# A change to a kernel

A Trainium2 kernel in raw Bass. Each change is traced through the code before it is run; then its result is given, and at the end why.

## The inputs

The reference program's inputs, by name, type and shape:

~~~text
x: float32 [3125, 128]
src: int32 [103125]
dst: int32 [103125]
edge_attr_32: float32 [103125, 32]
L0_gnn_W_msg: float32 [128, 128]
L0_gnn_b_msg: float32 [128]
L0_gnn_W_att: float32 [256, 1]
L0_gnn_b_att: float32 [1]
L0_gnn_W_ih: float32 [384, 128]
L0_gnn_b_ih: float32 [384]
L0_gnn_W_hh: float32 [384, 128]
L0_gnn_b_hh: float32 [384]
L0_gnn_gamma: float32 [128]
L0_gnn_beta: float32 [128]
L2_gnn_W_self: float32 [128, 128]
L2_gnn_b_self: float32 [128]
L2_gnn_W1: float32 [128, 128]
L2_gnn_gamma1: float32 [128]
L2_gnn_beta1: float32 [128]
L2_gnn_rm1: float32 [128]
L2_gnn_rv1: float32 [128]
L2_gnn_W2: float32 [128, 128]
L2_gnn_gamma2: float32 [128]
L2_gnn_beta2: float32 [128]
L2_gnn_rm2: float32 [128]
L2_gnn_rv2: float32 [128]
L3_gnn_W_l: float32 [128, 128]
L3_gnn_W_r: float32 [128, 128]
L3_gnn_W_e: float32 [32, 128]
L3_gnn_att: float32 [8, 16]
L3_gnn_bias: float32 [128]
L3_gnn_ln1_g: float32 [128]
L3_gnn_ln1_b: float32 [128]
L3_gnn_ln2_g: float32 [128]
L3_gnn_ln2_b: float32 [128]
L3_gnn_W1: float32 [128, 256]
L3_gnn_b1: float32 [256]
L3_gnn_W2: float32 [256, 128]
L3_gnn_b2: float32 [128]
~~~

## The kernel

This version passes the check below. Parts that the changes do not touch are left out, as marked.

~~~python
from contextlib import ExitStack
import concourse.bass as bass
from concourse import mybir
F32 = mybir.dt.float32
F16 = mybir.dt.float16
BF16 = mybir.dt.bfloat16
I32 = mybir.dt.int32
I16 = mybir.dt.int16
ALU = mybir.AluOpType
ACT = mybir.ActivationFunctionType
AX = mybir.AxisListType
ENGINE = mybir.EngineType
P = 128
D = 128
HEADS = 8
CH = D // HEADS
ROW = HEADS * (CH + 1)
# ... lines 18 to 29 left out
class Shapes:
    def __init__(self, n_nodes, n_edges):
        self.n = n_nodes
        self.nb = -(-n_nodes // P)
        self.last = n_nodes - (self.nb - 1) * P
# ... lines 35 to 38 left out
        assert self.tiles % 2 == 0
# ... lines 40 to 43 left out
        assert self.cut <= 512 and self.nc <= 16384 and self.nb * self.w <= SLOT
# ... lines 45 to 47 left out
        assert self.csteps <= 2048
        self.strides = -(-self.csteps // STRIDE)
        self.groups = -(-(self.pairs + self.nb - 1) // 2)
        self.padded = -(-self.groups // 16) * 16
    def rows(self, b):
        return P if b < self.nb - 1 else self.last
# ... lines 54 to 56 left out
    def up(self, step=1):
        self.n += step
        return self.sem, step
    def at(self, value):
        return self.base + value
class Net:
    def __init__(self, nc, ctx, s, io, out):
        self.nc, self.ctx, self.s, self.io, self.out = nc, ctx, s, io, out
        self.psum = ctx.enter_context(nc.psum_tensor("psum", [P, 8, 512], F32))
# ... lines 66 to 69 left out
    def sb(self, scope, name, shape, dt=F32, side="left"):
        self.names += 1
        return scope.enter_context(self.nc.sbuf_tensor(f"{name}_{self.names}", shape, dt, side=side))
    def dram(self, name, shape, dt=F32):
        return self.nc.dram_tensor(name, shape, dt, kind="Internal").ap()
    def flag(self, name, gathers=False):
        if self.free[gathers]:
            sem, base = self.free[gathers].pop()
        else:
            self.names += 1
            sem, base = self.ctx.enter_context(self.nc.semaphore(f"{name}_{self.names}")), 0
        self.held.append((gathers, Signal(sem, base)))
        return self.held[-1][1]
    def stage_over(self):
        for gathers, x in self.held:
            self.free[gathers].append((x.sem, x.base + x.n))
# ... lines 86 to 88 left out
    def values(self, engine, row, lo, hi, top):
        _, values = self.nc.values_load_multi_w_load_instructions(
            row[:, lo:hi], engines=[engine], min_val=0, max_val=top,
            skip_runtime_bounds_check_because="the tables are clamped to this range on the chip")
        return list(values)
class Registers:
    def __init__(self, k, engine, row, n, top, at_once=8):
        self.k, self.engine, self.row, self.n, self.top, self.at_once = k, engine, row, n, top, at_once
        self.ready = {}
        self.fill(0)
    def fill(self, i):
        if i < self.n:
            hi = min(self.n, i + self.at_once)
            self.ready.update(zip(range(i, hi), self.k.values(self.engine, self.row, i, hi, self.top)))
    def at(self, i):
        if i % self.at_once == 0:
            self.fill(i + self.at_once)
        return self.ready.pop(i)
    def take(self, i):
        self.fill(i + self.at_once)
        return [self.ready.pop(j) for j in range(i, min(i + self.at_once, self.n))]
class Path:
    def __init__(self, k, scope, name, last, every, src_table, dst_table, shift, windows, nsteps):
        self.k, self.last, self.every, self.src_table, self.dst_table = k, last, every, src_table, dst_table
        self.shift, self.windows = shift, windows
        self.tiles, self.width = last.shape[0] // every, src_table.shape[1]
# ... lines 115 to 129 left out
    def sync(self, e):
        io = self.k.io
        e.dma_start(self.win[:, :, :].rearrange("p t v -> p (t v)"), self.last.partition_broadcast(P)).then_inc(*self.loaded.up(16))
        e.dma_start(self.tile_no[:, :], io["c_tile_no"][0:self.tiles].partition_broadcast(P)).then_inc(*self.loaded.up(16))
# ... lines 134 to 158 left out
    def gpsimd(self, e):
        for c in range(self.nch):
            e.wait_ge(self.indexed.sem, self.indexed.at(c + 1))
            for to, table in ((self.src, self.src_table), (self.dst, self.dst_table)):
                e.indirect_dma_start(
                    to[:, c, :], None, table, bass.IndirectOffsetOnAxis(ap=self.index[:, c:c + 1], axis=0)).then_inc(*self.fetched.up(16))
class CountTables:
# ... lines 166 to 177 left out
    def stage(self, scope):
        k, s, n = self.k, self.k.s, self.k.s.csteps
        self.kb = -(-s.tiles // P)
        self.last = s.tiles - (self.kb - 1) * P
        self.cuts = [(lo, min(n, lo + 397)) for lo in range(0, n, 397)]
# ... lines 183 to 193 left out
        self.before = sb("before", [P, kb, n], F16)
# ... lines 195 to 198 left out
        self.fill, self.early = sb("c_fill", [1, s.strides], I32), sb("c_early", [1, s.strides])
# ... lines 200 to 208 left out
    def sync(self, e):
        io, kb, last, tiles = self.k.io, self.kb, self.last, self.k.s.tiles
        full = (kb - 1) * P
        e.dma_start(self.tile_no[:, :], io["c_tile_no"].partition_broadcast(P)).then_inc(*self.numbers_here.up(16))
        e.dma_start(self.step[:, :], io["c_step"]).then_inc(*self.numbers_here.up(16))
        e.wait_ge(self.blank.sem, self.blank.at(2))
        for rows, of, here in ((self.dst, io["dst_rows"], self.dst_here), (self.src, io["src_rows"], self.src_here)):
            for j in range(2):
                e.dma_start(rows[:, j, 0:kb - 1, :],
                                    of[j:j + full, :].rearrange("(b p) e -> p b e", p=P)).then_inc(*here.up(16))
                e.dma_start(rows[0:last, j, kb - 1, :], of[j + full:j + tiles, :]).then_inc(*here.up(16))
        e.dma_start(self.iota[:, :], io["c_iota"].partition_broadcast(P)).then_inc(*self.tables_here.up(16))
        e.dma_start(self.far[:, :], io["c_far"].partition_broadcast(P)).then_inc(*self.tables_here.up(16))
    def vector(self, e):
# ... lines 223 to 234 left out
        assert s.w == 5
# ... lines 236 to 256 left out
        for j, (what, op) in enumerate(((P - 1, ALU.bitwise_and), (7, ALU.logical_shift_right))):
# ... lines 258 to 269 left out
        for to, of in ((self.lows, self.iota), (self.keys, self.far)):
            e.tensor_copy(to[:, :, :], of[:, :].rearrange("p (n o) -> p n o", o=1)
                               .to_broadcast([P, of.shape[1], 2])).then_inc(*v.up())
        for c, (lo, hi) in enumerate(self.cuts):
# ... lines 274 to 289 left out
        e.wait_ge(self.emptied.sem, self.emptied.at(len(self.cuts)))
        self.places(e)
    def places(self, e):
        s, v = self.k.s, self.v
        assert STRIDE * PAIRS == 32 and SLOT == 128
# ... lines 295 to 298 left out
        e.tensor_scalar(self.fill[:, :], self.window[:, ::STRIDE], 3, None, ALU.logical_shift_right).then_inc(*v.up())
# ... lines 300 to 303 left out
        for to, more in ((self.clear, 1), (self.pair, PAIRS - 1)):
            e.tensor_scalar(to[:, :], self.fill[:, :], float(more), None, ALU.add).then_inc(*v.up())
        e.tensor_scalar(self.early[:, :], self.fill[:, :], 1.0, float(wide * (s.fills - 1)),
# ... lines 307 to 311 left out
        e.scalar_tensor_tensor(self.early[:, :], self.fill[:, :], float(wide), self.early[:, :],
# ... lines 313 to 319 left out
    def tensor(self, e):
# ... lines 321 to 323 left out
        for c, (lo, hi) in enumerate(self.cuts):
# ... lines 325 to 328 left out
            for q, parts in ((0, (0,)), (1, (1,)), (2, (2, 3)), (3, ())):
# ... lines 330 to 332 left out
                for i, (b, rows) in enumerate(terms):
                    deep = P if b < kb - 1 else self.last
                    last = e.matmul(bank[at + q][0:rows.shape[1], 0:few], rows[0:deep, :],
                                    self.before[0:deep, b, lo:hi], start=i == 0, stop=i == len(terms) - 1)
                last.then_inc(*self.summed.up())
        e.wait_ge(self.emptied.sem, self.emptied.at(len(self.cuts)))
        e.wait_ge(self.lows_kept.sem, self.lows_kept.at(len(self.cuts)))
    def scalar(self, e):
        for c, (lo, hi) in enumerate(self.cuts):
            e.wait_ge(self.summed.sem, self.summed.at(4 * c + 1))
            e.activation(self.low[:, lo:hi], self.k.bank[4 * (c % 2)][:, 0:hi - lo], ACT.Copy).then_inc(*self.lows_kept.up())
def tables(k, c):
# ... lines 345 to 349 left out
    with ExitStack() as scope:
# ... lines 351 to 353 left out
        groups = Path(k, scope, "e", io["dst_last"], 2, src_pairs, dst_pairs, 7, s.nb, 2 * s.padded)
        en = groups.nch
# ... lines 356 to 359 left out
        k.e_new = [k.dram(x, (s.padded, 2 * wide), BF16) for x in ("e_new_before", "e_new_behind")]
# ... lines 361 to 366 left out
        e_first = sb("first", [P, en])
# ... lines 368 to 375 left out
        rel_rows, *new_rows = (x.rearrange("g (k e) -> (g k) e", k=2) for x in (k.e_rel_rows, *k.e_new))
# ... lines 377 to 388 left out
        turns.append((rowf[:, :], pair[:, :, :].rearrange("p a c -> p (a c)")))
        early = len(turns)
        turns.append((rows3[:, :], trio[:, :, :].rearrange("p a c -> p (a c)")))
# ... lines 392 to 398 left out
        with k.nc.Block() as block:
            @block.vector
            def _(e):
                e.memset(k.eps[:, :], EPS).then_inc(*v.up())
                groups.vector(e, v)
                c.vector(e)
                e.memset(guard[:, :], -5.0).then_inc(*ends_ready.up())
                e.tensor_scalar(e_first[:, :], groups.window[:, :], float(P), None, ALU.mult).then_inc(*v.up())
                e.wait_ge(groups.fetched.sem, groups.fetched.at(32 * en))
                e.tensor_copy(e_dst[:, :, :], groups.dst[:, :, :]).then_inc(*v.up())
                t = v.n
                e.wait_ge(v.sem, v.at(t))
                e.tensor_copy(srcf[:, :, :], groups.src[:, :, :]).then_inc(*v.up())
# ... lines 412 to 414 left out
                e.tensor_copy(pair[:, 0, :], groups.tile[:, :]).then_inc(*v.up())
                e.tensor_copy(pair[:, 1, :], groups.window[:, :]).then_inc(*v.up())
# ... lines 417 to 421 left out
                for j, at in enumerate((0, wide - 1)):
                    e.scalar_tensor_tensor(ends[:, j, :], groups.window[:, :], 1024.0, key[:, :, at],
# ... lines 424 to 435 left out
                for j, at in enumerate((0, wide - 1)):
# ... lines 437 to 443 left out
            def _(e):
                c.tensor(e)
                e.wait_ge(ident_here.sem, ident_here.at(16))
                for i, (_, what) in enumerate(turns):
# ... lines 448 to 457 left out
            def _(e):
                c.gpsimd(e)
                groups.gpsimd(e)
# ... lines 461 to 464 left out
            def _(e):
                groups.sync(e)
# ... lines 467 to 492 left out
def count_matrix(k, c, counts, room):
# ... lines 494 to 498 left out
    with ExitStack() as scope:
# ... lines 500 to 507 left out
        with k.nc.Block() as block:
            @block.vector
            def _(e):
                e.memset(none[:, :], 0.0).then_inc(*consts.up())
                for q in range(chunks):
# ... lines 513 to 515 left out
                    for to, table, of in ((lows, c.lows, c.low), (keys, c.keys, c.key)):
                        wide_of = to.shape[3]
                        of_step = of[:, lo:lo + few].rearrange("p (n o i) -> p n o i", o=1, i=2)
                        every = table[:, :, :].rearrange("p (o v) i -> p o v i", o=1)
                        e.tensor_tensor(
                            to[:, q % ring, 0:few // 2, :, :], every.to_broadcast([P, few // 2, wide_of, 2]),
                            of_step.to_broadcast([P, few // 2, wide_of, 2]), ALU.is_equal).then_inc(*hots.up())
            @block.tensor
            def _(e):
# ... lines 525 to 529 left out
                for i in range(BANKS):
                    e.matmul(k.bank[i], none[:, 0:P], none[:, :], start=True, stop=True, skip_group_check=True)
                    last = clear(k.bank[i][:, 511:512])
                last.then_inc(*cleared.up())
                for j in range(s.strides):
# ... lines 535 to 540 left out
                    two = k.psum[:, bass.ds(2 * ahead, 2), :]
                    for i in range(2):
                        clear(two[:, i, 511:512])
                    if j % per == 0:
                        e.wait_ge(hots.sem, hots.at(2 * (j // per) + 2))
                    for i in range(j * STRIDE, min(s.csteps, (j + 1) * STRIDE)):
# ... lines 547 to 549 left out
                        last = e.matmul(flat[:, bass.ds(at, cols)], lows[hot], keys[hot], start=False, stop=True,
                                        skip_group_check=True)
                    last.then_inc(*counted.up())
            @block.scalar
            def _(e):
# ... lines 555 to 572 left out
                for fill in range(s.fills - 2, s.fills):
                    e.wait_ge(copied.sem, copied.at(copied.n))
                    pair = 2 * (fill % PAIRS)
                    few = min(STRIDE, s.windows - fill * STRIDE)
                    read_out(k.psum[:, pair:pair + 2, :],
                                       slice(fill * wide, fill * wide + few * w), few).then_inc(*copied.up())
# ... lines 579 to 614 left out
def load_nodes(k, e, to, loaded):
    s, full = k.s, (k.s.nb - 1) * P
    e.dma_start(to[:, 0:s.nb - 1, :], k.io["x"][0:full, :].rearrange("(b l) f -> l b f", l=P)).then_inc(*loaded.up(16))
    e.dma_start(to[0:s.last, s.nb - 1, :], k.io["x"][full:s.n, :]).then_inc(*loaded.up(16))
def layer0_sums(k, x_out, nodes, ht, counts):
# ... lines 620 to 624 left out
    with ExitStack() as scope:
# ... lines 626 to 638 left out
        with k.nc.Block() as block:
            @block.sync
            def _(e):
                e.wait_ge(padded.sem, padded.at(1))
                load_nodes(k, e, nodes, loaded)
                for to, what in ((w_msg[:, 0:D], io["L0_gnn_W_msg"]), (w_msg[:, D:D + 1], io["L0_gnn_W_att"][0:D, :]),
                                 (w_dst[:, :], io["L0_gnn_W_att"][D:2 * D, :]),
                                 (b_msg[:, :], io["L0_gnn_b_msg"].partition_broadcast(P)),
                                 (b_att[:, :], io["L0_gnn_b_att"].partition_broadcast(P))):
                    e.dma_start(to, what).then_inc(*loaded.up(16))
            @block.vector
            def _(e):
# ... lines 651 to 661 left out
                for n in range(s.nb * parts):
                    i, c = divmod(n, parts)
# ... lines 664 to 670 left out
            def _(e):
# ... lines 672 to 679 left out
                for n in range(s.nb * parts):
                    i, c = divmod(n, parts)
# ... lines 682 to 686 left out
            def _(e):
# ... lines 688 to 700 left out
                for c in range(8):
                    e.matmul(k.bank[c][:, 0:cut], w_dst[:, 0:1].to_broadcast([P, P]),
                                       ht[:, c * cut:(c + 1) * cut], start=True, stop=True).then_inc(*spread.up())
                e.wait_ge(kept.sem, kept.at(8))
                for n in range(s.nb * parts):
                    i, c = divmod(n, parts)
# ... lines 707 to 712 left out
def layer0_gates(k, x_out, nodes, ht):
    s, io, cut = k.s, k.io, k.s.cut
    agg = x_out[:, :, :].rearrange("p b f -> p (b f)")[:, 0:s.nc]
    new = nodes[:, :, :].rearrange("p b f -> p (b f)")
    with ExitStack() as scope:
# ... lines 718 to 727 left out
        with k.nc.Block() as block:
            @block.sync
            def _(e):
                for to, what in ((w_ih[:, :], io["L0_gnn_W_ih_t"]), (w_hh[:, :], io["L0_gnn_W_hh_t"]),
                                 (cols[:, 0:3], io["L0_gnn_b_ih_t"]), (cols[:, 3:6], io["L0_gnn_b_hh_t"]),
                                 (cols[:, 6:7], k.column("L0_gnn_gamma")), (cols[:, 7:8], k.column("L0_gnn_beta"))):
                    e.dma_start(to, what).then_inc(*loaded.up(16))
# ... lines 735 to 748 left out
            def _(e):
# ... lines 750 to 763 left out
                for c in range(8):
                    cs = slice(c * cut, (c + 1) * cut)
                    e.activation(new[:, cs], new[:, cs], ACT.Identity, bias=mv[:, 3:4], scale=mv[:, 2:3]).then_inc(*scaled.up())
            @block.vector
            def _(e):
                e.wait_ge(loaded.sem, loaded.at(16 * 6))
                e.tensor_tensor(bias[:, :], cols[:, 0:2], cols[:, 3:5], ALU.add).then_inc(*v.up())
                for c in range(8):
# ... lines 772 to 786 left out
                    e.tensor_tensor(new[:, cs], r, m, ALU.add).then_inc(*v.up())
# ... lines 788 to 790 left out
                    e.bn_stats(stats[:, c, :], new[:, c * cut:c * cut + real]).then_inc(*mixed.up())
# ... lines 792 to 862 left out
def hop(k, e, counts, halves, hopped, freed, first):
    s = k.s
    for b in range(s.nb):
        rows, q = s.rows(b), first + b
# ... lines 867 to 869 left out
        for i in range(s.nb):
            last = e.matmul(ps, counts[:, i, b * P:b * P + rows], halves[:, i, :], start=i == 0, stop=i == s.nb - 1)
        last.then_inc(*hopped.up())
def layer1(k, x, rdeg, counts):
    s = k.s
    share = -(-s.quads // s.nb)
    cuts = [(c, c * share, min((c + 1) * share, s.quads)) for c in range(s.nb) if c * share < s.quads]
    by_row = k.io["edge_t"].rearrange("i r e -> r i e")
    with ExitStack() as scope:
# ... lines 879 to 881 left out
        with ExitStack() as inner:
            rows = k.sb(inner, "hs", [P, s.nb, D])
            first = Halves(k, inner, x, halves[0], rows)
            v = k.flag("halves_vector")
            with k.nc.Block() as block:
# ... lines 887 to 890 left out
                def _(e):
                    first.scalar(e)
                @block.vector
                def _(e):
                    first.vector(e, v)
# ... lines 896 to 901 left out
        high, low, added = k.flag("high"), k.flag("low"), k.flag("added")
        part_here, part_summed = [k.flag("part_here") for _ in range(2)], k.flag("part_summed")
        with k.nc.Block() as block:
            @block.sync
            def _(e):
                for c, lo, hi in cuts:
# ... lines 908 to 917 left out
            def _(e):
                for n in range(3):
                    out = halves[(n + 1) % 2]
                    for b in range(s.nb):
# ... lines 922 to 925 left out
                        if q >= 4:
                            if n < 2 or b < 4:
                                e.wait_ge(low.sem, low.at(q - 3))
                            else:
                                e.wait_ge(added.sem, added.at(b - 3))
                        e.activation(tmp[0:r, q % 4, 0, :], k.bank[q % 8][0:r, D:2 * D], ACT.Copy,
                                              scale=rdeg[0:r, b:b + 1]).then_inc(*lower.up())
                        if n == 1 and b < len(cuts):
                            c, lo, hi = cuts[b]
# ... lines 935 to 941 left out
            def _(e):
                for n in range(3):
                    out = halves[(n + 1) % 2]
                    for b in range(s.nb):
# ... lines 946 to 961 left out
                        else:
                            e.tensor_tensor(x[0:r, b, :], x[0:r, b, :], t1, ALU.add).then_inc(*added.up())
                e.wait_ge(part_summed.sem, part_summed.at(len(cuts)))
                e.tensor_reduce(k.edge_sum[:, :], sums[:, 0:len(cuts)], AX.X, ALU.add).then_inc(*v.up())
        k.stage_over()
def layer2(k, x, rdeg, counts):
    s, io, cut = k.s, k.io, k.s.cut
    with ExitStack() as scope:
# ... lines 970 to 974 left out
        with ExitStack() as inner:
            halves = k.sb(inner, "halves", [P, s.nb, 2 * D + 1], F16)
            rows_of = mt[:, :].rearrange("p (b f) -> p b f", f=D)
            h = Halves(k, inner, x, halves, rows_of)
# ... lines 979 to 981 left out
            with k.nc.Block() as block:
                @block.sync
                def _(e):
                    for j, name in enumerate(names):
# ... lines 986 to 1017 left out
                def _(e):
                    for b in range(s.nb):
# ... lines 1020 to 1022 left out
                        e.transpose(k.bank[b % 8][:, 0:P], rows_of[:, b, :], k.ident[:, :]).then_inc(*turned.up())
# ... lines 1024 to 1031 left out
            with k.nc.Block() as block:
                @block.tensor
                def _(e):
                    for b in range(s.nb):
# ... lines 1036 to 1039 left out
                        for i in range(s.nb):
                            last = e.matmul(ps, counts[:, i, b * P:b * P + r], halves[:, i, :],
                                            start=i == 0, stop=i == s.nb - 1)
                        last.then_inc(*hopped.up())
# ... lines 1044 to 1076 left out
        with k.nc.Block() as block:
            @block.sync
            def _(e):
                for j, name in enumerate(("W1", "W2", "W_self")):
# ... lines 1081 to 1115 left out
def rows_of(row, blocks):
    return row[:, :].rearrange("p (o f) -> p o f", o=1).to_broadcast([P, blocks, row.shape[1]])
# ... lines 1118 to 1138 left out
def project(k, x, h, xr, own, w_e):
# ... lines 1140 to 1142 left out
    with ExitStack() as scope:
# ... lines 1144 to 1147 left out
        att, some, mean = sb("att_rows", [P, D]), sb("att_some", [P, 3, D]), sb("mean", [P, ROW])
# ... lines 1149 to 1156 left out
        with k.nc.Block() as block:
            @block.sync
            def _(e):
                for j in range(4):
                    e.dma_start(raw[j * DE:(j + 1) * DE, 2, :], io["L3_gnn_W_e"]).then_inc(*loaded.up(16))
                for to, what in ((att[:, :], io["att_row"].partition_broadcast(P)),
                                 (raw[:, 0, :], io["L3_gnn_W_l"]), (raw[:, 1, :], io["L3_gnn_W_r"]),
                                 (cols[:, 0:1], k.column("L3_gnn_ln1_g")), (cols[:, 1:2], k.column("L3_gnn_ln1_b"))):
                    e.dma_start(to, what).then_inc(*loaded.up(16))
                for lo in range(0, s.nb, part):
                    hi = min(lo + part, s.nb)
                    full = min(hi, s.nb - 1)
                    e.wait_ge(kept.sem, kept.at(2 * hi))
                    e.dma_start(k.xl[lo * P:full * P, :].rearrange("(b l) f -> l b f", l=P),
                                          xl[:, lo:full, :]).then_inc(*stored.up(16))
                    if hi == s.nb:
                        e.dma_start(k.xl[full * P:s.n, :], xl[0:s.last, full, :]).then_inc(*stored.up(16))
# ... lines 1174 to 1181 left out
            def _(e):
                e.wait_ge(widened.sem, widened.at(3))
                e.matmul(k.bank[7][:, 0:ROW], k.edge_sum[:, 0:1].to_broadcast([P, P]), flat[2],
# ... lines 1185 to 1194 left out
            def _(e):
# ... lines 1196 to 1199 left out
                e.scalar_tensor_tensor(some[:, :, :], raw[:, :, :], NEG_SLOPE, rows_of(att, 3), ALU.mult, ALU.mult).then_inc(*v.up())
                t = v.n
                e.wait_ge(v.sem, v.at(t))
                e.tensor_reduce(w[:, :, :, CH], some[:, :, :].rearrange("p j (h c) -> p j h c", c=CH),
# ... lines 1204 to 1215 left out
                for b in range(s.nb):
# ... lines 1217 to 1228 left out
                    e.tensor_tensor(zs, zs, rows_of(mean, few), ALU.add).then_inc(*v.up())
                    t = v.n
                    heads = zs.rearrange("p b (h c) -> p b h c", c=CH + 1)
                    e.wait_ge(v.sem, v.at(t))
                    e.scalar_tensor_tensor(heads[:, :, :, 0:CH], heads[:, :, :, 0:CH], 0.0,
                                                    att_of(k, few), ALU.max, ALU.mult).then_inc(*v.up())
                    t = v.n
                    e.wait_ge(v.sem, v.at(t))
                    e.tensor_reduce(own[:, lo:b + 1, :], heads, AX.X, ALU.add).then_inc(*v.up())
        k.stage_over()
def att_of(k, rows):
    return k.att[:, :, 0:CH].rearrange("p (o h) c -> p o h c", o=1).to_broadcast([P, rows, HEADS, CH])
class Batch:
    def __init__(self, i, first, n):
# ... lines 1243 to 1276 stand in the diff
        return 2 * (u + 1) + sum(b.first <= u for b in plan)
    def new_rows(b):
        return 16 * 2 * sum(a.n for a in plan if a.two == b.two and a.i <= b.i)
    with ExitStack() as scope:
        def sb(name, shape, dt=F32):
            return k.sb(scope, name, shape, dt)
        src, regs = sb("src", [P, 4 * s.padded], I32), sb("regs", [1, 2, steps], I32)
        place, iota = sb("place", [P, 16]), sb("iota", [P, P])
        rel, minus_rel = sb("rel", [P, 4 * s.padded]), sb("minus_rel", [P, 4 * s.padded])
        rows, edges = sb("rows", [P, ring, 4 * ROW]), sb("edges", [P, slots, P])
        rel_row, hot = sb("rel_row", [P, slots, 4 * P], I16), sb("hot", [P, 2, 4 * P])
        z, alpha = sb("z", [P, 2, 4 * ROW]), sb("alpha", [P, 2, 4, 16, HEADS])
        new, trial, last = sb("new", [P, 2, 2, 4 * P], BF16), sb("trial", [P, 2, 4 * P]), sb("last", [P, 4 * P])
# ... lines 1290 to 1298 left out
        apart = sb("apart", [P, 2, 4, P])
        rows2 = sb("rows2", [P, 2, D])
        v, s_own = k.flag("attention_vector"), k.flag("attention_scalar")
        loaded, ready, own_here = k.flag("attention_loaded"), k.flag("attention_ready"), k.flag("own_rows_here")
        got = [k.flag("rows_got", True) for _ in range(slots)]
        edge_here, rel_here = ([k.flag(q) for _ in range(slots)] for q in ("edges_here", "rel_here"))
        new_here = [k.flag("new_here") for _ in range(2)]
        hots, products, sums, leaky, alphas = (k.flag(q) for q in ("hots", "logit_products", "sums", "leaky", "alphas"))
        turned, trials, lines_here, lines_kept, chained = (k.flag(q) for q in (
            "alpha_turned", "trials", "lines_here", "lines_kept", "chained"))
        carries_here, carried, tops, less, exps = (k.flag(q) for q in (
            "carries_here", "carried", "tops", "alpha_less", "alpha_exp"))
# ... lines 1311 to 1317 stand in the diff
        def pair_of(g):
            return k.psum[:, 2 * (g % 2):2 * (g % 2) + 2, 0:2 * ROW]
        def rows_at(g):
            return rows[:, g % ring, :]
        def weight_of(u, lo, hi):
            b = batch_of(u)
            return weight[:, b.two, :, u - b.first, lo:hi]
        with k.nc.Block() as block:
            @block.sync
            def _(e):
                for to, what in ((src[:, :], k.e_src), (place[:, :], io["c_step"]), (rel[:, :], k.e_rel),
                                 (regs[:, :, :], k.e_regs[:, 0:steps].rearrange("(o a) n -> o a n", o=1)),
                                 (iota[:, :], io["c_iota"].partition_broadcast(P)),
                                 (by_pair[:, :, :, :], k.e_rows[0:2, 0:steps].rearrange("(o a) (n v) -> o a n v", o=1, v=2)),
                                 (firsts[:, :, :].rearrange("p n v -> p (n v)"), k.e_rows[2, 0:steps].partition_broadcast(HEADS)),
                                 (rows2[:, 0, :], io["L3_gnn_bias"].partition_broadcast(P)),
                                 (rows2[:, 1, :], io["L3_gnn_b2"].partition_broadcast(P))):
                    e.dma_start(to, what).then_inc(*loaded.up(16))
                e.wait_ge(loaded.sem, loaded.at(here))
                pair = Registers(k, ENGINE.SP, regs[0:1, 0, :], 2 * groups, s.pairs)
                pairs_t = io["edge_t"].rearrange("q (v r) e -> (q v) r e", v=2)
                def fetch(g):
                    r, old = g % slots, g - slots
                    two = pair.at(2 * g), pair.at(2 * g + 1)
                    if old >= 0:
                        e.wait_ge(products.sem, products.at(old + 1))
                    for j, at in enumerate(two):
                        e.dma_start(edges[j * P // 2:(j + 1) * P // 2, r, :], pairs_t[bass.ds(at, 1), :, :]
                                                    .rearrange("o r e -> (o r) e")).then_inc(*edge_here[r].up(16))
                    if old >= 0:
                        e.wait_ge(hots.sem, hots.at(old + 1))
                    e.dma_start(rel_row[:, r, :], k.e_rel_rows[g, :].partition_broadcast(P)).then_inc(*rel_here[r].up(16))
                for g in range(groups):
                    if g in begun:
                        b = begun[g]
                        if b.i >= 2:
                            e.wait_ge(less.sem, less.at(3 * (b.i - 1)))
                        for j in range(2):
                            for c in range(b.n):
                                at = slice(HEADS * c, HEADS * (c + 1))
                                e.dma_start(
                                    new[at, b.two, j, :], k.e_new[j][g + c, :].partition_broadcast(HEADS)).then_inc(*new_here[b.two].up(16))
                    fetch(g)
                e.wait_ge(products.sem, products.at(groups))
                e.dma_start(xr[:, 0:s.nb - 1, :], k.xl[0:full, :].rearrange("(b l) f -> l b f", l=P)).then_inc(*own_here.up(16))
                e.dma_start(xr[0:s.last, s.nb - 1, :], k.xl[full:s.n, :]).then_inc(*own_here.up(16))
                e.wait_ge(own_here.sem, own_here.at(32))
            @block.gpsimd
            def _(e):
                e.wait_ge(loaded.sem, loaded.at(here))
                for g in range(groups):
                    r = g % slots
                    if g >= slots:
                        e.wait_ge(sums.sem, sums.at(g - slots + 1))
                    if g >= ring:
                        e.wait_ge(weighted.sem, weighted.at(g - ring + 1))
                    for j in range(4):
                        at = 4 * g + j
# ... lines 1376 to 1383 stand in the diff
                    r, two, pair = g % slots, g % 2, pair_of(g)
                    node_rows = [xr[:, bass.ds(block_of.at(2 * g + j), 1), :].rearrange("p o f -> p (o f)") for j in range(2)]
                    e.wait_ge(hots.sem, hots.at(g + 1))
                    e.wait_ge(edge_here[r].sem, edge_here[r].at(2 * lap(g)))
                    if g >= 2:
                        e.wait_ge(sums.sem, sums.at(g - 1))
                    for j in range(4):
                        if j % 2 == 0:
                            e.matmul(pair[:, j // 2, :], edges[:, r, :], w_e[:, j:j + 2, :].rearrange("p j f -> p (j f)"),
                                     start=True, stop=False)
                        final = e.matmul(pair[:, j // 2, j % 2 * ROW:(j % 2 + 1) * ROW], hot[:, two, j * P:(j + 1) * P],
                                         node_rows[j // 2], start=False, stop=j % 2 == 1)
                    final.then_inc(*products.up())
                def turn_alpha(b):
                    e.wait_ge(alphas.sem, alphas.at(b.over))
                    if b.i:
                        e.wait_ge(weights.sem, weights.at(2 * b.i))
                    for j in range(4):
                        e.transpose(turn_bank[0:b.lines, j * P:(j + 1) * P], alpha[:, b.two, j, 0:b.n, :]
                                              .rearrange("p c h -> p (c h)"), k.ident[:, :]).then_inc(*turned.up())
                def turn_ends(b):
                    for j, at in enumerate((4 * P - 1, 0)):
# ... lines 1406 to 1413 left out
                def turn_weights(b):
# ... lines 1415 to 1419 left out
                    for j in range(4):
                        e.transpose(misc[:, j * P:j * P + b.lines], last[0:b.lines, j * P:(j + 1) * P],
                                            k.ident[0:b.lines, 0:b.lines]).then_inc(*back.up())
                def sum_rows(u):
                    at, bank = u % deep, k.bank[6 + u % 2]
                    if u >= 2:
                        e.wait_ge(added.sem, added.at(adds(u - 2)))
                    if u in begun:
                        i = begun[u].i
                        e.wait_ge(spread.sem, spread.at(3 * i + 3))
                        e.matmul(bank[:, 2 * wide:2 * wide + scaled], is_first[:, :], factor[:, :], start=True, stop=False)
                        e.matmul(bank[:, 2 * wide:2 * wide + scaled], others[:, :], ones[:, :],
                                            start=False, stop=True).then_inc(*factors.up())
                    e.wait_ge(hot_scalar.sem, hot_scalar.at(u + 1))
                    if vector_hots(u):
                        e.wait_ge(hot_vector.sem, hot_vector.at(vector_hots(u)))
                    e.wait_ge(filled.sem, filled.at(u + 1))
                    e.wait_ge(weighted.sem, weighted.at(u + 1))
                    for j in range(4):
                        to = bank[:, j // 2 * wide:(j // 2 + 1) * wide]
                        final = e.matmul(to, near_hot[:, at, j, :], both[:, at, j, :], start=j % 2 == 0, stop=j % 2 == 1)
                    final.then_inc(*totals.up())
# ... lines 1442 to 1456 stand in the diff
                    if b.i:
                        e.wait_ge(chained.sem, chained.at(4 * b.i))
                    for j in range(2):
                        to, mark = line[:, j, :, 1:b.n + 1], fresh[:, j, :, 1:b.n + 1]
                        if j:
                            to, mark = to[:, :, ::-1], mark[:, :, ::-1]
                        e.activation(mark, begins[:, j:j + 1, b.first:b.over].to_broadcast([1, HEADS, b.n]),
                                                   ACT.Copy).then_inc(*lines_kept.up())
                        e.wait_ge(lines_here.sem, lines_here.at(2 * b.i + 2))
                        e.activation(to, misc[0:1, j * P:j * P + b.lines]
                                                   .rearrange("p (c h) -> p h c", h=HEADS), ACT.Copy).then_inc(*lines_kept.up())
                def exponentials(b):
# ... lines 1469 to 1471 left out
                    e.activation(fall[:, b.two, 2:3], fall[:, b.two, 1:2], ACT.Exp).then_inc(*exps.up())
                def keep_weights(b):
                    if b.i >= 2:
                        e.wait_ge(weighted.sem, weighted.at(plan[b.i - 2].over))
                        e.wait_ge(filled.sem, filled.at(plan[b.i - 2].over))
                    for j, bank in enumerate((turn_bank, misc)):
                        e.wait_ge(back.sem, back.at(8 * b.i + 4 * j + 4))
                        e.activation(
                            weight[:, b.two, :, 0:b.n, j * HEADS:(j + 1) * HEADS],
                            bank[:, :].rearrange("p (k c h) -> p k c h", k=4, h=HEADS)[:, :, 0:b.n, :], ACT.Copy).then_inc(*weights.up())
                def fill(u):
                    at, mine = u % deep, scalar_hots(u)
                    if u >= deep:
                        e.wait_ge(totals.sem, totals.at(u - deep + 1))
                    e.wait_ge(weights.sem, weights.at(2 * batch_of(u).i + 2))
                    e.activation(both[:, at, :, D:], weight_of(u, 0, 2 * HEADS), ACT.Copy).then_inc(*filled.up())
                    if u >= 2:
                        e.wait_ge(hot_scalar.sem, hot_scalar.at(u - 1))
                    for j in range(mine):
                        e.activation(apart[:, u % 2, j, :], iota[:, :], ACT.Abs,
                                            bias=minus_rel[:, 4 * u + j:4 * u + j + 1]).then_inc(*far.up())
                    e.wait_ge(far.sem, far.at(far.n))
                    e.activation(near_hot[:, at, 0:mine, :], apart[:, u % 2, 0:mine, :], ACT.Relu,
# ... lines 1495 to 1509 stand in the diff
            @block.vector
            def _(e):
                e.memset(acc[:, :, :], 0.0).then_inc(*v.up())
                e.memset(ones[:, :], 1.0).then_inc(*v.up())
                e.memset(line[:, :, :, 0], NONE).then_inc(*v.up())
                e.memset(fresh[:, :, :, 0], NONE).then_inc(*v.up())
                e.wait_ge(loaded.sem, loaded.at(here))
                e.tensor_reduce(begins[:, :, :], by_pair[:, :, :, :], AX.X, ALU.min).then_inc(*v.up())
                t = v.n
                e.wait_ge(v.sem, v.at(t))
                e.tensor_scalar(minus_rel[:, :], rel[:, :], -1.0, None, ALU.mult).then_inc(*ready.up())
                heads = k.ident[0:HEADS, 0:HEADS]
                e.tensor_copy(mask[:, 0:D].rearrange("p (h c) -> p h c", c=CH),
                                   heads.rearrange("p (h o) -> p h o", o=1).to_broadcast([HEADS, HEADS, CH])).then_inc(*v.up())
                e.tensor_copy(mask[:, D:], heads).then_inc(*v.up())
                e.wait_ge(v.sem, v.at(v.n))
                block_of = Registers(k, ENGINE.DVE, regs[0:1, 1, :], 2 * groups, s.nb - 1)
                def one_hots(g):
                    e.wait_ge(rel_here[g % slots].sem, rel_here[g % slots].at(lap(g)))
                    if g >= 2:
                        e.wait_ge(products.sem, products.at(g - 1))
                    e.tensor_scalar(hot[:, g % 2, :], rel_row[:, g % slots, :], place[:, 0:1], None, ALU.is_equal).then_inc(*hots.up())
                def add_rows(g):
                    e.wait_ge(products.sem, products.at(g + 1))
                    e.wait_ge(got[g % slots].sem, got[g % slots].at(4 * lap(g)))
# ... lines 1535 to 1542 left out
                def head_sums(g):
# ... lines 1544 to 1547 left out
                    e.tensor_reduce(alpha[:, b.two, :, g - b.first, :], z[:, g % 2, :].rearrange(
                        "p (v h c) -> p v h c", v=4, h=HEADS), AX.X, ALU.add).then_inc(*alphas.up())
                def scan(b, j, initial):
                    to, at, what = trial[0:b.lines, j, :], new[0:b.lines, b.two, j, :], turn_bank[0:b.lines, :]
                    if j:
                        to, at, what = to[:, ::-1], at[:, ::-1], what[:, ::-1]
                    return e.tensor_tensor_scan(to, at, what, initial, ALU.add, ALU.max)
                def scan_alone(b):
                    e.wait_ge(turned.sem, turned.at(4 * b.i + 4))
                    e.wait_ge(new_here[b.two].sem, new_here[b.two].at(new_rows(b)))
# ... lines 1558 to 1582 left out
                def below_top(b):
# ... lines 1584 to 1588 left out
                    e.tensor_tensor(fall[:, b.two, 0:1], carry[0:HEADS, 0:1], trial[0:HEADS, 0, 0:1], ALU.subtract).then_inc(*v.up())
                    t = v.n
                    e.scalar_tensor_tensor(last[0:b.lines, :], new[0:b.lines, b.two, 1, :], 0.0, top,
                                                   ALU.is_lt, ALU.mult).then_inc(*less.up())
                    e.wait_ge(v.sem, v.at(t))
                    e.scalar_tensor_tensor(fall[:, b.two, 1:2], new[0:HEADS, b.two, 0, 0:1], 0.0,
                                                   fall[:, b.two, 0:1], ALU.is_equal, ALU.mult).then_inc(*less.up())
                def spread_fall(b):
                    if b.i:
                        e.wait_ge(factors.sem, factors.at(b.i))
                    node = firsts[:, b.first, 0:1]
                    e.tensor_scalar(is_first[:, :], iota[0:HEADS, :], node, None, ALU.is_equal).then_inc(*spread.up())
                    e.tensor_scalar(others[:, :], iota[0:1, :], node[0:1, :], None, ALU.not_equal).then_inc(*spread.up())
                    e.wait_ge(exps.sem, exps.at(2 * b.i + 2))
                    e.tensor_scalar(factor[:, :], mask[:, :], fall[:, b.two, 2:3], None, ALU.mult).then_inc(*spread.up())
                def weigh(u):
                    at, b = u % deep, batch_of(u)
                    if u >= deep:
                        e.wait_ge(totals.sem, totals.at(u - deep + 1))
# ... lines 1608 to 1611 left out
                    e.tensor_tensor(
                        both[:, at, :, 0:D].rearrange("p v (h c) -> p v h c", c=CH),
                        rows_at(u).rearrange("p (v h c) -> p v h c", v=4, h=HEADS)[:, :, :, 0:CH],
                        weight_of(u, 0, HEADS).rearrange("p v (h o) -> p v h o", o=1).to_broadcast([P, 4, HEADS, CH]),
                        ALU.mult).then_inc(*weighted.up())
                def add(u):
                    bank = k.bank[6 + u % 2]
                    blocks = [acc[:, bass.ds(block_of.at(2 * u + j), 1), :].rearrange("p o f -> p (o f)") for j in range(2)]
                    e.wait_ge(totals.sem, totals.at(u + 1))
                    if u in begun:
                        to = blocks[0][:, 0:scaled]
                        if u:
                            e.wait_ge(added.sem, added.at(adds(u - 1)))
                        e.wait_ge(factors.sem, factors.at(begun[u].i + 1))
                        e.tensor_tensor(to, to, bank[:, 2 * wide:2 * wide + scaled], ALU.mult).then_inc(*added.up())
# ... lines 1627 to 1650 stand in the diff
                            part(b)
        k.stage_over()
def feed_forward(k, x, h, acc, xr, own):
    s, io = k.s, k.io
    wide = 400
    assert wide * 8 == s.nb * P
    full = (s.nb - 1) * P
    with ExitStack() as scope:
        def sb(name, shape, dt=F32):
            return k.sb(scope, name, shape, dt)
        w1, w2, cols = sb("w1", [P, 2 * D]), sb("w2f", [P, 2, D]), sb("cols4", [P, 4])
        den, mid = sb("den", [P, s.nb, HEADS]), sb("mid4", [P, 2, s.nb * P])
# ... lines 1663 to 1670 left out
        def per_head(m):
            return m.rearrange("p b (h o) -> p b h o", o=1).to_broadcast([P, s.nb, HEADS, CH])
# ... lines 1673 to 1675 left out
        with k.nc.Block() as block:
            @block.sync
            def _(e):
                for to, what in ((w1[:, :], io["L3_gnn_W1"]),
# ... lines 1680 to 1682 left out
                    e.dma_start(to, what).then_inc(*loaded.up(16))
                e.wait_ge(done.sem, done.at(s.nb))
                e.dma_start(k.out[0:full, :].rearrange("(b l) f -> l b f", l=P), x[:, 0:s.nb - 1, :]).then_inc(*output.up(16))
                e.dma_start(k.out[full:s.n, :], x[0:s.last, s.nb - 1, :]).then_inc(*output.up(16))
# ... lines 1687 to 1734 left out
            def _(e):
# ... lines 1736 to 1739 left out
                for i in range(16):
                    c, j = divmod(i, 2)
# ... lines 1742 to 1745 left out
            def _(e):
                affine.tensor(e)
                e.wait_ge(loaded.sem, loaded.at(16 * 5))
                for i in range(16):
                    c, j = divmod(i, 2)
# ... lines 1751 to 1791 left out
def layouts(inputs):
# ... lines 1793 to 1798 left out
    dst = np.concatenate([dst, np.full(room, s.pad_dst, dst.dtype)])
# ... lines 1800 to 1819 left out
def kernel(**inputs):
# ... lines 1821 to 1825 left out
    io = {name: nc.dram_tensor(name, a.shape, mybir.dt.from_np(a.dtype), kind="ExternalInput").ap()
# ... lines 1827 to 1831 left out
~~~

## The check

Each version is built for the chip and then run in the instruction-level simulator with its race detector on. The run must end, and the outputs must be finite and agree with the reference within bounds. A version can fail by a data race, a semaphore race, a deadlock, NaN or inf, wrong values, a read of memory that it has not written, or a refusal by the build. The simulator fills memory that was never written with NaN and refuses most reads of bytes that still belong to an earlier tile.

## Change 1, to the kernel above

~~~diff
--- before.py
+++ after.py
@@ -1243,34 +1243,50 @@
         self.i, self.first, self.n = i, first, n
         self.over, self.two, self.lines = first + n, i % 2, n * HEADS
 def batches(groups):
-    full, rest = divmod(groups, 16)
+    full = max(0, groups - 16) // 16
+    rest = groups - 16 * full
     sizes = [16] * full
-    if rest:
-        last = (16 + rest) // 3
-        sizes = sizes[:-1] + [16 + rest - last, last]
-        if sizes[-2] > 16:
-            sizes[-2:] = [16, rest]
+    while rest:
+        n = min(16, rest if rest <= 4 else max(4, (rest + 1) // 2))
+        sizes.append(n)
+        rest -= n
     found, first = [], 0
     for i, n in enumerate(sizes):
         found.append(Batch(i, first, n))
         first += n
     return found
+def schedule(plan, groups, lag, late):
+    slots, u = [], 0
+    while u < groups:
+        t, due = len(slots), []
+        while u < groups and len(due) < (2 if t >= late else 1) and t >= lag:
+            if next(b for b in plan if b.first <= u < b.over).over + 6 > t:
+                break
+            due.append(u)
+            u += 1
+        slots.append(due)
+    return slots
 def attention(k, x, h, xr, w_e, acc):
     s, io, groups = k.s, k.io, k.s.groups
     steps = 2 * s.padded
     ring, slots, ahead, deep, lag = 28, 6, 4, 4, 22
     wide = D + 2 * HEADS
     scaled = D + HEADS
+    cuts = s.nb // 5
+    assert s.nb % 5 == 0
     here = 16 * 9
     full = (s.nb - 1) * P
     plan = batches(groups)
+    due = schedule(plan, groups, lag, groups - 32)
+    due.append([])
+    slot_of = {u: t for t, some in enumerate(due) for u in some}
     begun = {b.first: b for b in plan}
     def batch_at(t, piece):
         return next((b for b in plan if b.over + piece == t), None)
     def batch_of(g):
         return next(b for b in plan if b.first <= g < b.over)
     def scalar_hots(u):
-        return 4 if u < groups - lag - 2 else 2
+        return 4 if slot_of[u] < groups - 2 else 2
     def vector_hots(u):
         return sum(4 - scalar_hots(i) for i in range(u + 1))
     def adds(u):
@@ -1311,7 +1327,7 @@
         back, weights = k.flag("turned_back"), k.flag("weights")
         spread, factors, filled, weighted = (k.flag(q) for q in ("spread", "factors", "filled", "weighted"))
         far, hot_scalar, hot_vector = k.flag("apart"), k.flag("hot_by_scalar"), k.flag("hot_by_vector")
-        totals, added, biased = k.flag("totals"), k.flag("added"), k.flag("biased")
+        totals, added = k.flag("totals"), k.flag("added")
         turn_bank, misc = k.bank[4], k.bank[5]
         def lap(g):
             return 16 * (g // slots + 1)
@@ -1376,8 +1392,6 @@
                         e.indirect_dma_start(
                             rows[:, g % ring, j * ROW:(j + 1) * ROW], None, k.xl,
                             bass.IndirectOffsetOnAxis(ap=src[:, at:at + 1], axis=0)).then_inc(*got[r].up(16))
-                e.tensor_tensor(h[:, :, :], h[:, :, :], rows2[:, 0:1, :].to_broadcast([P, s.nb, D]), ALU.add).then_inc(*biased.up())
-                e.tensor_tensor(x[:, :, :], x[:, :, :], rows2[:, 1:2, :].to_broadcast([P, s.nb, D]), ALU.add).then_inc(*biased.up())
             @block.tensor
             def _(e):
                 def logits(g):
@@ -1442,15 +1456,15 @@
                 e.wait_ge(loaded.sem, loaded.at(here))
                 block_of = Registers(k, ENGINE.PE, regs[0:1, 1, :], 2 * groups, s.nb - 1)
                 logits(0)
-                for t in range(groups + lag):
+                for t in range(len(due)):
                     if t + 1 < groups:
                         logits(t + 1)
                     for piece, turn in ((0, turn_alpha), (1, turn_ends), (2, turn_carries), (5, turn_weights)):
                         b = batch_at(t, piece)
                         if b:
                             turn(b)
-                    if t >= lag:
-                        sum_rows(t - lag)
+                    for u in due[t]:
+                        sum_rows(u)
             @block.scalar
             def _(e):
                 def keep_ends(b):
@@ -1495,15 +1509,15 @@
                                                bias=1.0, scale=-1.0).then_inc(*hot_scalar.up())
                 e.wait_ge(loaded.sem, loaded.at(here))
                 e.wait_ge(ready.sem, ready.at(1))
-                for t in range(groups + lag):
+                for t in range(len(due)):
                     b = batch_at(t, 1)
                     if b:
                         keep_ends(b)
                     b = batch_at(t, 5)
                     if b:
                         keep_weights(b)
-                    if 0 <= t + 1 - lag < groups:
-                        fill(t + 1 - lag)
+                    for u in (due[t + 1] if t + 1 < len(due) else []):
+                        fill(u)
                     b = batch_at(t, 4)
                     if b:
                         exponentials(b)
@@ -1627,24 +1641,29 @@
                     for j, to in enumerate(blocks):
                         e.wait_ge(added.sem, added.at(adds(u) - 2 + j))
                         e.tensor_tensor(to, to, bank[:, j * wide:(j + 1) * wide], ALU.add).then_inc(*added.up())
+                def add_bias(i):
+                    c, second = divmod(i, 2)
+                    to = (x if second else h)[:, 5 * c:5 * c + 5, :]
+                    e.tensor_tensor(to, to, rows_of(rows2[:, second, :], 5), ALU.add).then_inc(*v.up())
                 one_hots(0)
                 one_hots(1)
-                for t in range(groups + lag + 1):
-                    u = t - lag
+                for t in range(len(due)):
                     if t + 2 < groups:
                         one_hots(t + 2)
                     if t < groups:
                         add_rows(t)
-                    if u in begun:
-                        spread_fall(begun[u])
-                    if 0 <= u < groups:
+                    for u in due[t]:
+                        if u in begun:
+                            spread_fall(begun[u])
                         weigh(u)
                     if t < groups:
                         bend(t)
-                    if u >= 1:
-                        add(u - 1)
+                    for u in due[t - 1] if t else []:
+                        add(u)
                     if t < groups:
                         head_sums(t)
+                    if t < 2 * cuts:
+                        add_bias(t)
                     for piece, part in ((0, scan_alone), (2, scan_ends), (3, scan_all), (4, below_top)):
                         b = batch_at(t, piece)
                         if b:
~~~

### Trace

1. The hunks in order.
 - `batches`: new batch sizes, so `Batch.first/over/two/lines` change.
 - `schedule`: new; up to two `sum_rows` per slot once `t >= late`.
 - `attention` head: `cuts`, `due` and `slot_of` are added, and `scalar_hots` is keyed by slot.
 - Flags: `biased` goes.
 - gpsimd: two `tensor_tensor` adds on `h` and `x` go.
 - tensor: the loop runs over `range(len(due))`, with `sum_rows(u)` for each u in `due[t]` (banks 6 and 7, `totals`, `factors`).
 - scalar: same range, with `fill(u)` for each u in `due[t + 1]` (`both`, `near_hot`, `filled`, `hot_scalar`).
 - vector: `add_bias` is added, and `spread_fall`, `weigh` and `add` follow `due`.

2. Batch sizes. `full = max(0, groups - 16) // 16` and `rest = groups - 16 * full`. With groups at least 16, rest lies in 16..31.
 - rest 16 gives 8, 4, 4.
 - rest 20 gives 10, 5, 4, 1.
 - rest 24 gives 12, 6, 4, 2.
 - rest 31 gives 16, 8, 4, 3.
 The loop takes `rest` itself only when `rest <= 4`. For rest of 5 or more, n is below rest, so something remains. For every `groups` of at least 16 the final batch therefore has at most 4 groups, and it has i >= 1. The old code gave a last batch of (16 + rest)//3 or `rest` beside a 16, so its tail was usually much longer.

3. Schedule of sums. For a full batch, first = over - 16, and u = first has t = u + 22 = over + 6. The test `over + 6 > t` is false, so there is no delay. For the last batch, `due` reaches at least slot over + 6, so piece 5 of every batch lies inside `range(len(due))`. No turn is dropped.

4. Is any buffer depth broken by two sums in a slot? Take `due[t]` = {u, u+1} and `due[t-1]` = {u-2, u-1}.
 - Scalar `fill(u+1)` in slot t-1 waits for `totals` u-2, which is `sum_rows(u-3)`, in slot t-2 or before.
 - Tensor `sum_rows(u)` waits for `adds(u-2)`. Vector runs `add(u-2)` in slot t, after `weigh(u)` and `weigh(u+1)`.
 - Of `totals`, those weighs wait only for u-3 and u-2, meaning sums up to u-3, from slot t-2.
 This part closes.

5. `vector_hots(u)` sums 4 - `scalar_hots(i)`. Slots rise with u, so counts stay monotone, and scalar and tensor use the same function. The vector lines that make these hots (1608-1611) are left out, so they are not judged.

6. Bias adds. `rows_of(rows2[:, second, :], 5)` broadcasts [P, D] to [P, 5, D]. The slice `5 * c:5 * c + 5` with c in 0..4 covers 25 blocks, and `wide * 8 == s.nb * P` with wide 400 gives nb = 25. `rows2` is loaded before `wait_ge(loaded.sem, loaded.at(here))` on vector. Each block is touched once per tensor. The operands are SBUF fp32 on VectorE, which is legal. No printed line waits on `biased`, so its removal strands nothing in view.

7. Do short batches keep the turn pipeline in order? Tensor runs its pieces at slots over+0 (`turn_alpha`), +1, +2 and +5 (`turn_weights`). `turn_alpha(b)`, after its wait on `alphas`, has
 `if b.i: e.wait_ge(weights.sem, weights.at(2 * b.i))`.
 `weights` gets two increments per batch from scalar `keep_weights`, so 2i is reached only after `keep_weights` of batch i-1. That function waits `back.at(8 * b.i + 4 * j + 4)`; for its j = 1 the count is 8(i-1) + 8, the full eight of batch i-1. The four printed `misc` transposes with `back.up()` in `turn_weights(i-1)` are part of that eight.

8. Full batches. With over_{i-1} = 16 and over_i = 32, tensor runs `turn_weights(i-1)` at slot 21 and `turn_alpha(i)` at slot 32. This is in order. With a batch of 8, the slots are over+5 and then over+8, still in order.

9. Last batch, size n <= 4. With n = 4 and over_{i-1} = X, over_i = X + 4. Tensor reaches `turn_alpha(i)` at slot X + 4 and waits for `weights` 2i. `turn_weights(i-1)` stands at slot X + 5, later on the same tensor stream. Scalar's `keep_weights(i-1)` waits for `back` from exactly that instruction. The cycle is tensor wait on `weights`, scalar wait on `back`, and `back` behind the tensor wait. With n = 1, 2 or 3 the distance is wider.

10. Can the wait be satisfied otherwise? `weights.up()` stands only in `keep_weights` among the printed lines, and its value is absolute for batch i-1. Size 5 would hang too, because the tuple lists piece 0 before piece 5 in one slot. Size 6 is the smallest that works. Tensor executes its waits in stream order; the Trainium skill's reorder window only pulls weight loads ahead of matmuls and moves no later transpose past a blocked wait.

11. Vector has the same trouble. For n = 4, slot X + 4 calls `scan_alone(i)` before `below_top(i-1)`. `scan_alone(i)` waits `turned.at(4 * b.i + 4)`, which the blocked `turn_alpha(i)` must give. So `less` for batch i-1 never arrives either, a second closed cycle through the weights of batch i-1.

12. Weighing. The build-time Python raises nothing visible, and the depth checks hold up to the tail. No printed access before the tail loses its ordering. The cyclic wait follows from every possible `groups` of 16 or more, on every schedule. The forecast is a deadlock at the first tail batch shorter than six groups, in `turn_alpha` on `weights`.

Verdict before the run: it deadlocks (chance of passing: 3 in 100).

### Result

The version deadlocked.

~~~text
DeadlockException: Deadlock detected!
simulate(): machine quiescent with 7 timeline(s) still parked — deadlock:
  Core 0: DVE waits for SP, SP waits for DVE.
  Core 0: DVE is stuck at I-51176 (EventSemaphore, just before kernel.py:1545): c_blank_75 (Sem114) is 783 and must be >= 799. SP I-30675 (DMACopy, kernel.py:1365) would add 16, but comes 12 instructions after I-30655, where SP is stuck.
  Core 0: SP is stuck at I-30655 (DMACopy, kernel.py:1374): alpha_less_203 (Sem138) is 36 and must be >= 39. DVE I-51190 (TensorTensor, kernel.py:1602) would add 1, but comes 8 instructions after I-51176, where DVE is stuck; 13 more instructions would add to it.
  Core 0: ACT is stuck at I-43371 (Activation, kernel.py:1484): alpha_less_203 (Sem138) is 36 and must be >= 37. SP I-51942 (DMACopy, kernel.py:1704) would add 16, but comes 46 instructions after I-30655, where SP is stuck; 13 more instructions would add to it.
  Core 0: PE is stuck at I-40860 (EventSemaphore, just before kernel.py:1406): ident_here_42 (Sem104) is 225 and must be >= 226. DVE I-51177 (TensorScalarPtr, kernel.py:1545) would add 1, but comes 1 instruction after I-51176, where DVE is stuck; 4 more instructions would add to it.
  Core 0: PL is stuck at I-33687 (EventSemaphore, just before kernel.py:1392): e_indexed_21 (Sem101) is 211 and must be >= 212. DVE I-51181 (TensorTensor, kernel.py:1551) would add 1, but comes 3 instructions after I-51176, where DVE is stuck; 6 more instructions would add to it.
~~~

## Trying a fix

`alpha_less_203` is `less`. SP, at `e_new` loads of batch 14, needs `less.at(3 * (14 - 1))` = 39; it stands at 36. The missing three come from `below_top(12)`, at the end of slot over+4. DVE is stuck earlier, in `one_hots` under the reused name `c_blank_75`, whose row copy SP issues only after those loads. Row g is needed in slot g - 2, so a batch followed by another needs n - 2 > 4, at least 7. The counters fit groups = 214, so `max(4, (rest + 1) // 2)` gives 11, 6, 4, 1; the 6 closes the cycle. The tensor cycle of steps 9 and 10 is separate and needs 6. A repair must keep every tail batch at 7 or more; sizes cure both cycles, moving one wait would not.

~~~diff
--- before.py
+++ after.py
@@ -1248,5 +1248,5 @@
     sizes = [16] * full
     while rest:
-        n = min(16, rest if rest <= 4 else max(4, (rest + 1) // 2))
+        n = min(16, rest if rest < 14 else rest - 7)
         sizes.append(n)
         rest -= n
~~~

A rest of 22 now gives 15 and 7, and any rest of 16 to 31 leaves no batch below 7, so `less` and `weights` arrive before they are needed. The paired sums then run for the first time, in slots 182 to 223. Recounted, the 28-row ring, the four-deep buffers, both banks and `factors` hold there. The risk is a race in left-out lines 1608 to 1611 or around `add_bias`, which moved to VectorE. Chance of passing: 86 in 100.

The patched version passed the check.

The run confirms that the two cycles are gone and that the paired sums and `add_bias` pass; it was not run on a chip. The patch cures the fault but gives up the halving tail: 214 groups get 15 and 7, as before the change. "must keep every tail batch at 7 or more" is too strong: the last batch needs only 6. `batches` still asserts neither minimum. "The paired sums then run for the first time" is false: in the deadlocked run VectorE stopped in slot 207, and pairs were due from slot 182 to 189 and from 198 to 205. What runs for the first time is the rest of the tail, on the new sizes.

## Why change 1 failed

In-order waits decide it. SP stops at row X + n, where X ends batch i-2 and n is the size of batch i-1, while `below_top(i-2)` in DVE slot X + 4 lies behind `one_hots` of row X + 6. Before the change a next-to-last batch had 12 or more groups, which kept SP's stop beyond that look-ahead. A chip would hang on the same cycle.

The trace in hindsight. Right outcome, wrong cause: steps 9 to 11 decided it with a `weights`/`back` cycle that the run never reached. Step 12 is false: "in `turn_alpha` on `weights`". PE is stuck waiting for a DVE one-hot, and the cycle met first is SP on `less` against DVE on `rel_here`. Step 10's "Size 6 is the smallest that works" is false for a batch with another behind it: with the `new` loads where they stand, 7 is the smallest that SP's wait allows. SP's `new` loads were never traced. Step 3's "no delay" for a full batch is false once sums are paired: with 214 groups row 176, the first of the last full batch, comes up in slot 190 and is held until slot 198, which is its batch's `over + 6`. The cycle of steps 9 and 11 is real by the code, but not run. The patched version lacks it: its last batch has 7 groups, so `turn_weights` at X + 5 precedes `turn_alpha` at X + 7, X being the end of the batch before. The deadlocked run got past all the bias adds and the first paired sums, but did not finish what steps 4 to 6 describe; the patched version keeps `schedule` and the bias adds unchanged and passed the check.

To carry over. When a change shrinks pipeline batches, recheck every engine's wait on an earlier batch, the DMA queue's included, against how far the consumer's look-ahead needs that queue to have gone, and find the smallest batch size each wait allows.
